# A change to a kernel

A Trainium2 kernel in raw Bass. Each change is traced through the code before it is run; then its result is given, and at the end why.

## The inputs

From the reference program:

~~~python
kernel_name = 'mk_gnn_resnorm_d2_gnn_r8_43d098'
~~~

The reference program's inputs, by name, type and shape:

~~~text
x: float32 [6250, 128]
src: int32 [100000]
dst: int32 [100000]
edge_attr_64: float32 [100000, 64]
edge_weight: float32 [100000]
L0_gnn_Wm: float32 [257, 128]
L0_gnn_bm: float32 [128]
L0_gnn_W1: float32 [256, 128]
L0_gnn_b1: float32 [128]
L0_gnn_W2: float32 [128, 128]
L0_gnn_b2: float32 [128]
L1_gnn_node_att_W: float32 [3, 128, 128]
L1_gnn_rel_att_W: float32 [3, 128, 128]
L1_gnn_rel_att_W1: float32 [3, 64, 128]
L1_gnn_rel_att_b1: float32 [3, 128]
L1_gnn_rel_att_W2: float32 [3, 128]
L1_gnn_rel_att_b2: float32 [3]
L1_gnn_node_fc_W: float32 [128, 128]
L1_gnn_node_fc_b: float32 [128]
L1_gnn_edge_fc_W: float32 [64, 64]
L1_gnn_edge_fc_b: float32 [64]
L1_gnn_out_fc_W: float32 [256, 128]
L1_gnn_out_fc_b: float32 [128]
L1_gnn_gate_W: float32 [128, 1]
L1_gnn_gate_b: float32 [1]
~~~

## The kernel

This version passes the check below. Parts that the changes do not touch are left out, as marked.

~~~python
from contextlib import ExitStack
import concourse.bass as bass
from concourse import mybir
F32 = mybir.dt.float32
I32 = mybir.dt.int32
BF16 = mybir.dt.bfloat16
F32R = mybir.dt.float32r
ALU = mybir.AluOpType
ACT = mybir.ActivationFunctionType
X = mybir.AxisListType.X
P = 128
N, E, D, DE, M = 6250, 100000, 128, 64, 3
NT = -(-E // P)
TC = -(-NT // P)
W = 32
JC = 8
JP = JC * P
GJ = 4
NG = 4
# ... lines 20 to 24 left out
NP = NBLK * P
ACCW = NP + W
# ... lines 27 to 32 left out
MAXIT = -(-(NT + -(-N // W)) // IJ)
# ... lines 34 to 41 left out
    def wait(self, n=None):
# ... lines 43 to 53 left out
def sems(nc, ctx, *names):
    return [ctx.enter_context(nc.semaphore(n)) for n in names]
def tensors(nc, ctx):
    def sb(name, shape, dt=F32):
        return ctx.enter_context(nc.sbuf_tensor(name, shape, dt))
    t = {}
    t["ident"] = sb("ident", [P, P])
    t["ones"] = sb("ones", [P, P])
    t["iota_w"] = sb("iota_w", [P, GJ, W])
# ... lines 63 to 68 left out
    t["hT"] = sb("hT", [P, ACCW])
    t["has_n"] = sb("has_n", [P, NBLK])
    t["gate_n"] = sb("gate_n", [P, NBLK])
    t["acc"] = sb("acc", [P, 4, ACCW])
    t["gate_col"] = sb("gate_col", [P, M, JP])
    t["att_col"] = sb("att_col", [P, JP])
    t["psum"] = [ctx.enter_context(nc.psum_tensor(f"bank{i}", [P, 512], F32)) for i in range(8)]
    return t
def region(nc, ctx, name, words):
    return Carve(ctx.enter_context(nc.sbuf_tensor(name, [P, words], F32))[:, :])
class Carve:
    def __init__(self, region):
        self.region, self.at = region, 0
    def __call__(self, cols, dt=F32, parts=P):
        words = cols if dt in (F32, I32) else -(-cols // 2)
        ap = self.region[0:parts, self.at:self.at + words]
        self.at += words
        assert self.at <= self.region.shape[1], self.at
        return ap if dt == F32 else ap.bitcast(dt)
def phase_tables(nc, t, i, d):
    with ExitStack() as ctx:
        (ld, ldw, cst, ch, stt, peS, peR, jr, peT, cpT, flat, back, pb, bcp, brow) = sems(
# ... lines 91 to 93 left out
        ldx = sems(nc, ctx, "a_x_even_loaded", "a_x_odd_loaded")
        bst = sems(nc, ctx, "a_b_even_stored", "a_b_odd_stored")
        ca = region(nc, ctx, "a_region", 12600)
# ... lines 97 to 101 left out
        accf = t["acc"][:, :, :].rearrange("p a b -> p (a b)")
# ... lines 103 to 115 left out
        zero = ca(M * P)
# ... lines 117 to 130 left out
        bank = t["psum"]
        ident, ones = t["ident"], t["ones"]
# ... lines 133 to 135 left out
        def _(pool):
            c = Count(pool, cst)
            c.add(nc.gpsimd.memset(ident[:, :], 0.0))
            c.add(nc.gpsimd.memset(ones[:, :], 1.0))
            c.wait()
            c.add(nc.gpsimd.affine_select(out=ident[:, :], in_=ident[:, :], compare_op=ALU.not_equal, fill=1.0,
# ... lines 142 to 146 left out
            c.add(nc.gpsimd.iota(t["iota_w"][:, :, :], [[0, GJ], [1, W]], base=0, channel_multiplier=0,
# ... lines 148 to 152 left out
            pool.wait_ge(ch, CH_TJ)
# ... lines 154 to 157 left out
        def _(sp):
# ... lines 159 to 169 left out
            sp.wait_ge(ch, CH_REC)
            sp.dma_start(d["tiles"].rearrange("(c p) w -> p c w", p=P), rec).then_inc(stt, 16)
            sp.dma_start(d["gates"][NT // IJ * IJ:TC * P, :], zero[0:TC * P - NT // IJ * IJ, :]).then_inc(flat, 16)
# ... lines 173 to 182 left out
            sp.wait_ge(ch, CH_FLAGS)
# ... lines 184 to 191 left out
            sp.wait_ge(ch, CH_BASE)
            sp.dma_start(d["base"].rearrange("(c p) -> c p", p=P), baseI).then_inc(back, 16)
            sp.wait_ge(back, 16)
# ... lines 195 to 200 left out
        def _(dve):
            c = Count(dve, ch)
# ... lines 203 to 226 left out
            c.add(nc.vector.memset(zero, 0.0))
# ... lines 228 to 242 left out
            c.link(nc.vector.scalar_tensor_tensor(base, tmp8, float(W), job[:, :, FIRST], ALU.mult, ALU.add))
            c.link(nc.vector.tensor_scalar(base, base, float(N), None, ALU.min))
            c.link(nc.vector.tensor_tensor(rel, job[:, :, DST:DST + P],
                                           base.unsqueeze(2).to_broadcast([P, JC, P]), ALU.subtract))
            c.link(nc.vector.tensor_scalar(valid, rel, 0.0, None, ALU.is_ge))
            c.link(nc.vector.scalar_tensor_tensor(valid, rel, float(W), valid, ALU.is_lt, ALU.mult))
# ... lines 249 to 258 left out
            assert c.n == CH_BASE
            for n, dst in enumerate((t["src_col"], t["rel_col"], t["end_col"])):
                for half in range(2):
                    dve.wait_ge(peT, 2 + 2 * n + half)
                    nc.vector.tensor_copy(dst[:, half * 512:half * 512 + 512],
                                          bank[2 + half][:, :]).then_inc(cpT, 1)
        @block.tensor
        def _(pe):
            pe.wait_ge(cst, 9)
            def product(c):
                pe.wait_ge(ldx[c % 2], 16 * (c // 2 + 1))
                if c:
                    pe.wait_ge(bcp, c)
                for b in range(CB):
                    o = bank[4 + b // 4][:, b % 4 * P:b % 4 * P + P]
                    last = nc.tensor.matmul(o, xr[c % 2][:, b * P:(b + 1) * P], ws, start=True, stop=True)
                last.then_inc(pb, 1)
            pe.wait_ge(ldw, 32)
            product(0)
            pe.wait_ge(ch, CH_KM)
            nc.tensor.matmul(bank[0][:, 0:TC], upper, km, start=True, stop=False)
            nc.tensor.matmul(bank[0][:, 0:TC], ones[:, :], kcum, start=False, stop=True)
            nc.tensor.matmul(bank[1][:, 0:1], ones[:, :], kall, start=True, stop=True).then_inc(peS, 1)
            pe.wait_ge(ch, CH_KM + 2)
            for k in range(TC):
                last = nc.tensor.matmul(bank[2 + k // 4][:, k % 4 * P:k % 4 * P + P],
                                        rec[:, k, START:START + 1].to_broadcast([P, P]), ident[:, :],
                                        start=True, stop=True)
            last.then_inc(peR, 1)
            for c in range(1, NCH):
                product(c)
            pe.wait_ge(ch, CH_FLAGS)
            nc.tensor.matmul(bank[0][0:JC, 0:P], base, ident[:, :], start=True, stop=True).then_inc(peT, 1)
            for n, field in enumerate((job[:, :, SRC:SRC + P], rel, relend)):
                for half in range(2):
                    if n:
                        pe.wait_ge(cpT, 2 * n - 1 + half)
                    for k in range(4):
                        last = nc.tensor.matmul(bank[2 + half][:, k * P:(k + 1) * P], field[:, half * 4 + k, :],
                                                ident[:, :], start=True, stop=True)
                    last.then_inc(peT, 1)
        @block.scalar
        def _(act):
            for c in range(NCH):
                act.wait_ge(pb, c + 1)
                if c >= 2:
                    act.wait_ge(bst[c % 2], 16 * (c // 2))
                nc.scalar.activation(bo[c % 2][:, 0:4 * P], bank[4][:, :], ACT.Copy)
                nc.scalar.activation(bo[c % 2][:, 4 * P:CN], bank[5][:, 0:CN - 4 * P], ACT.Copy).then_inc(bcp, 1)
CH_KM = 13
CH_REC = CH_KM + 3 + 1 + 5
CH_TJ = CH_REC + 2 + 2 + JC + 1
CH_FLAGS = CH_TJ + 12 + 5
CH_BASE = CH_FLAGS + 1
def group_bases(nc, t, eng_type, it, q):
    _, v = nc.values_load_multi_w_load_instructions(
        t["base_row"][0:1, bass.ds(it * IJ + q * GJ, GJ)], engines=[eng_type], min_val=0, max_val=N,
        skip_runtime_bounds_check_because="the table's entries are held to at most N when it is made")
    return v
def iterations(eng, t):
    return eng.value_load(t["nit"][0:1, 0:1], min_val=NT // IJ, max_val=MAXIT)
def gather_rows(nc, pool, t, table, idx, rows, idx_ready, slot_free, gathered, stored=None, ahead=False):
    nit = iterations(pool, t)
    def group(it, q):
        pool.wait_ge(idx_ready, it * NG + (q + 1))
        for sem, per in slot_free:
            pool.wait_ge(sem, it * (NG * per) + (q + 1) * per)
        if stored:
            pool.wait_ge(stored[q], it * 16 + 16)
        hold(pool)
        for j in range(GJ):
            s = q * GJ + j
            pool.indirect_dma_start(rows[:, s, :], None, table,
                                    bass.IndirectOffsetOnAxis(idx[:, s:s + 1], 0)).then_inc(gathered[q], 16)
    with pool.Fori(0, nit) as it:
        for q in range(NG):
            group(it, q)
    if ahead:
# ... lines 337 to 353 stand in the diff
        idx = ca(IJ, I32)
        rst = [ca(G4, BF16) for _ in range(NG)]
# ... lines 356 to 361 stand in the diff
        rt = [[ca(G4) for _ in range(M)] for _ in range(2)]
        gout = [cb(G4) for _ in range(2)]
        bf, b1, w2 = ca(M), ca(M), ca(M)
        w2m = ca(M * W)
        ww9 = cb(P, BF16)
        ones16 = cb(P, BF16)
        weT, w1, be = cb(2 * DE, parts=DE), cb(M * P, parts=DE), cb(1, parts=DE)
        start = cb(16)
        bank = t["psum"]
        p1b, p2b, p3b, tb, gb = bank[0:2], bank[2], bank[3], bank[4:7], bank[7]
        ident, ones = t["ident"], t["ones"]
        P3 = [p3b[:, h * 256:h * 256 + 256].rearrange("p (a j w) -> p a j w", a=2, j=GJ) for h in range(2)]
        block = ctx.enter_context(nc.Block())
        CREDIT = NG
# ... lines 376 to 382 stand in the diff
        def _(sp):
            sp.dma_start(weT[:, 0:DE], i["weT"]).then_inc(wld, 16)
            sp.dma_start(weT[:, DE:2 * DE], i["weT"]).then_inc(wld, 16)
            sp.dma_start(w1.rearrange("d (m f) -> d m f", m=M), i["w1"].rearrange("m d f -> d m f")).then_inc(wld, 16)
            sp.dma_start(be, i["be"]).then_inc(wld, 16)
            sp.dma_start(b1, i["b1T"]).then_inc(wld, 16)
            sp.dma_start(w2, i["w2T"]).then_inc(wld, 16)
            sp.wait_ge(zero, 2)
            sp.dma_start(ww9[0:9, :], d["ww9"]).then_inc(wld, 16)
            nit = iterations(sp, t)
            def load(it, q):
                s = q % NG
                at = (it * NG + q) * G4
                sp.wait_ge(scd, it * NG + (q + 1))
                hold(sp)
                sp.dma_start(rst[s], d["reset"][bass.ds(at, G4)].partition_broadcast(P)).then_inc(ld[s], 16)
                sp.wait_ge(p1, it * NG + (q + 1))
                hold(sp)
                sp.dma_start(w9[s][0:9, :], d["w9"][:, bass.ds(at, G4)]).then_inc(ld[s], 16)
                sp.wait_ge(es, it * NG + (q + 1))
                hold(sp)
                for half in range(2):
                    sp.dma_start(ea[s][half * DE:(half + 1) * DE, :],
                                 i["eaT"][bass.ds(it * NG + q, 1), :, :].rearrange("a d e -> (a d) e")
                                 ).then_inc(ld[s], 16)
            load(0, 0)
            load(0, 1)
            with sp.Fori(0, nit) as it:
                for q in range(NG):
                    load(it, q + 2)
                    sp.wait_ge(gc, it * NG + (q + 1 + CREDIT))
                    hold(sp)
                    store_gates(sp, d, gout[q % 2], it * NG + q, gst[q % 2])
            sp.wait_ge(wld, 7 * 16)
            sp.wait_ge(ld[1], nit * 64 + 64)
            hold(sp)
            for n in range(2):
                sp.wait_ge(gst[n], nit * 32 + 16)
            hold(sp)
        @block.tensor
        def _(pe):
            pe.wait_ge(wld, 7 * 16)
            nc.tensor.matmul(bank[0][:, 0:M * P], weT, w1, start=True, stop=True)
            for m in range(M):
                last = nc.tensor.matmul(bank[1][:, m:m + 1], w1[:, m * P:(m + 1) * P], be, start=True, stop=True)
            last.then_inc(pre, 1)
            pe.wait_ge(pre2, 1)
            nit = iterations(pe, t)
            def rows_in(it, q):
                s = q % NG
                pe.wait_ge(gat[s], it * 64 + 64 * (q // NG + 1))
                pe.wait_ge(ld[s], it * 64 + 64 * (q // NG + 1))
                pe.wait_ge(scd, it * NG + (q - 2 + 1 + CREDIT))
                b = p1b[q % 2]
                nc.tensor.matmul(b[:, :], ww9, w9[s], start=True, stop=False)
                for j in range(GJ):
                    last = nc.tensor.matmul(b[:, j * P:(j + 1) * P], rows[:, s * GJ + j, :], ident[:, :],
                                            start=False, stop=(j == GJ - 1))
                last.then_inc(p1, 1)
            def mlp(it, q):
                pe.wait_ge(es, it * NG + (q + 1 + CREDIT))
                for m in range(M):
                    if m < 2:
                        pe.wait_ge(ra, it * (2 * NG) + (2 * (q - 1 + CREDIT) + m + 1))
                    else:
                        pe.wait_ge(rd, it * NG + (q + CREDIT))
                    nc.tensor.matmul(tb[m][:, :], wfr[:, m * P:(m + 1) * P], ear[q % 2][:, :], start=True, stop=False)
                    nc.tensor.matmul(tb[m][:, :], wfr[:, (M + m) * P:(M + m + 1) * P], ear[q % 2][:, :],
                                     start=False, stop=True).then_inc(tm, 1)
            def rows_back(it, q):
                pe.wait_ge(scd, it * NG + (q + 1 + CREDIT))
                pe.wait_ge(st, it * NG + (q + CREDIT))
                for j in range(GJ):
                    last = nc.tensor.transpose(p2b[:, j * P:(j + 1) * P], scan[q % 2][:, j * P:(j + 1) * P],
                                               ident[:, :])
                last.then_inc(t2, 1)
            def dots(it, q):
                pe.wait_ge(ra, it * (2 * NG) + 2 * (q + 1 + CREDIT))
                pe.wait_ge(rd, it * NG + (q + 1 + CREDIT))
                pe.wait_ge(gc, it * NG + (q + CREDIT))
                for m in range(M):
                    last = nc.tensor.matmul(gb[m * W:(m + 1) * W, :], w2m[:, m * W:(m + 1) * W], rt[q % 2][m],
                                            start=True, stop=True)
                last.then_inc(dt, 1)
            def pick(it, q):
                pe.wait_ge(st, it * NG + (q + 1 + CREDIT))
# ... lines 469 to 476 stand in the diff
            mlp(0, 0)
            rows_back(0, 0)
            with pe.Fori(0, nit) as it:
                for q in range(NG):
                    rows_in(it, q + 1)
                    mlp(it, q + 1)
# ... lines 483 to 488 stand in the diff
            act.wait_ge(zero, 2)
            def relus(it, q):
                for m in range(2):
                    act.wait_ge(tm, it * (3 * NG) + (3 * (q + CREDIT) + m + 1))
                    if m == 0:
                        act.wait_ge(dt, it * NG + (q - 2 + 1 + CREDIT))
# ... lines 495 to 501 stand in the diff
            with act.Fori(0, nit) as it:
# ... lines 503 to 514 stand in the diff
            c.add(nc.vector.memset(scan[(NG - 1) % 2], -BIG))
            nc.vector.memset(t["acc"][:, 0:2, :], 0.0).then_inc(zero, 1)
            c.add(nc.vector.memset(ww9, 0.0))
            c.add(nc.vector.memset(ones16, 1.0))
            c.add(nc.vector.memset(w2m, 0.0))
            for q in range(NG - 1):
                c.add(nc.vector.memset(w9[q], 0.0))
            c.wait()
            nc.vector.memset(w9[NG - 1], 0.0).then_inc(zero, 1)
            nc.vector.tensor_copy(idx, t["src_col"][:, 0:IJ]).then_inc(idxr, NG)
            dve.wait_ge(pre, 1)
            c.link(nc.vector.tensor_copy(wfr[:, 0:M * P], bank[0][:, 0:M * P]))
            c.add(nc.vector.tensor_copy(w2m.rearrange("p (m w) -> p m w", m=M)[:, :, 0], w2))
            c.link(nc.vector.tensor_tensor(wfr[:, M * P:2 * M * P], bank[0][:, 0:M * P],
                                           wfr[:, 0:M * P].bitcast(F32), ALU.subtract))
            nc.vector.tensor_tensor(bf, bank[1][:, 0:M], b1, ALU.add).then_inc(pre2, 1)
            c.wait()
            nit = iterations(dve, t)
            iota = t["iota_w"][:, :, :]
            def ahead(it, q):
                s = q % NG
                g = it * NG
                again = q // NG
                col = it * IJ + q * GJ
                dve.wait_ge(ld[s], it * 64 + 64 * (again + 1))
                dve.wait_ge(tm, it * (3 * NG) + 3 * (q - 2 + 1 + CREDIT))
                nc.vector.tensor_copy(ear[q % 2][:, :], ea[s]).then_inc(hp, 1)
                dve.wait_ge(hp, g + (q + 1))
                nc.vector.tensor_tensor(ear[q % 2][DE:P, :], ea[s][DE:P, :], ear[q % 2][DE:P, :].bitcast(F32),
                                        ALU.subtract).then_inc(es, 1)
                dve.wait_ge(p1, g + (q + 1 + CREDIT))
                dve.wait_ge(t2, g + (q - 2 + 1 + CREDIT))
                dve.wait_ge(scd, g + (q + CREDIT))
                nc.vector.tensor_tensor_scan(scan[q % 2], rst[s], p1b[q % 2][:, :],
                                             scan[(q + 1) % 2][:, G4 - 1:G4], ALU.add, ALU.max).then_inc(scd, 1)
                dve.wait_ge(ex, g + (q + 1))
                rel = t["end_col"][:, bass.ds(col, GJ)].unsqueeze(2).to_broadcast([P, GJ, W])
                nc.vector.tensor_tensor(ends[s].rearrange("p (j w) -> p j w", j=GJ), iota, rel,
                                        ALU.is_equal).then_inc(ehd, 1)
                nc.vector.tensor_tensor(ends16[s].rearrange("p (j w) -> p j w", j=GJ), iota, rel,
                                        ALU.is_equal).then_inc(ehd, 1)
                dve.wait_ge(gat[s], it * 64 + 64 * (again + 1))
                hold(dve)
                nc.vector.tensor_copy(idx[:, s * GJ:(s + 1) * GJ],
                                      t["src_col"][:, bass.ds(col + IJ, GJ)]).then_inc(idxr, 1)
                dve.wait_ge(tm, it * (3 * NG) + 3 * (q + 1 + CREDIT))
                dve.wait_ge(dt, g + (q - 2 + 1 + CREDIT))
                nc.vector.tensor_scalar(rt[q % 2][2], tb[2][:, :], bf[:, 2:3], 0.0, ALU.add,
                                        ALU.max).then_inc(rd, 1)
            ahead(0, 0)
            with dve.Fori(0, nit) as it:
                for q in range(NG):
                    ahead(it, q + 1)
                    dve.wait_ge(dt, it * NG + (q + 1 + CREDIT))
                    dve.wait_ge(gst[q % 2], it * 32 + (16 * (q // 2) + 16))
                    nc.vector.tensor_copy(gout[q % 2][0:M * W, :], gb[0:M * W, :]).then_inc(gc, 1)
def hold(eng):
    eng.nop(nofuse=True)
def store_gates(sp, d, src, g, sem):
    sp.dma_start(d["gates"][bass.ds(g * GJ, GJ), :].rearrange("t (m e) -> m t e", m=M),
                 src[0:M * W:W, :].rearrange("m (t e) -> m t e", t=GJ)).then_inc(sem, 16)
def phase_softmax(nc, t, i, d, gates):
    heads = M if gates else 1
    with ExitStack() as ctx:
        (ld, gat, sg, tr, fs, cl, req, giv, xr, xd, done, ws, wl, tr2, tr2c, ch) = sems(
            nc, ctx, *[("c_" if gates else "e_") + n for n in (
                "loaded", "gathered", "sigmoid", "transposed", "flat_stored",
                "chunks_loaded", "carry_asked", "carry_given", "exp_asked", "exp_done", "head_done",
                "weights_stored",
                "weights_loaded", "back_transposed", "back_copied", "chain")])
        ca = region(nc, ctx, "c_region" if gates else "e_region", 11400)
        valid, keep, stop = ca(FLAT), ca(FLAT), ca(FLAT)
        never, reset, go = ca(FLAT), ca(FLAT), ca(FLAT)
        v, f, b, e = ca(FLAT), ca(FLAT), ca(FLAT), ca(FLAT)
        mins = ca(3)
        minrow = [ca(P, parts=1) for _ in range(3)]
        row = ca(P, parts=1)
        crow = ca(P + 1, parts=1)
        ccol = ca(1)
# ... lines 594 to 596 left out
        if gates:
            cb = Carve(t["acc"][:, 2:4, :].rearrange("p a b -> p (a b)"))
# ... lines 599 to 604 left out
        bank = t["psum"]
        ident, ones = t["ident"], t["ones"]
# ... lines 607 to 652 left out
        def _(pe):
            if not gates:
                for k in range(JC):
                    last = nc.tensor.transpose(bank[2 + k // 4][:, k % 4 * P:k % 4 * P + P],
                                               t["att_col"][:, k * P:(k + 1) * P], ident[:, :])
                last.then_inc(tr, 1)
            n = 0
            for k in (1, 2) if gates else (0, 1, 2):
                n += 1
                pe.wait_ge(req, n)
                nc.tensor.matmul(bank[0][0:1, 0:P], mins[:, k:k + 1], ident[:, :], start=True, stop=True
                                 ).then_inc(giv, 1)
            for m in range(heads):
                for last_state, off in (fwd, bwd) if gates else (fwd, bwd, fwd, bwd):
                    n += 1
                    pe.wait_ge(req, n)
                    nc.tensor.matmul(bank[0][0:1, 0:P], last_state, ident[:, :], start=True, stop=True
# ... lines 670 to 675 left out
            for m in range(heads):
                for half in range(2):
                    if m:
                        pe.wait_ge(tr2c, 2 * m - 1 + half)
                    for k in range(4):
                        last = nc.tensor.transpose(bank[2 + half][:, k * P:(k + 1) * P],
                                                   out[m][:, (half * 4 + k) * P:(half * 4 + k + 1) * P], ident[:, :])
                    last.then_inc(tr2, 1)
        @block.vector
        def _(dve):
            c = Count(dve, ch)
# ... lines 687 to 704 left out
            def carried(last, through, op0, op1, init, back):
# ... lines 706 to 708 left out
                if back:
# ... lines 710 to 739 left out
            for m in range(heads):
                for half in range(2):
                    dve.wait_ge(tr2, 2 * m + half + 1)
                    dst = t["gate_col"][:, m, :] if gates else t["att_col"][:, :]
                    nc.vector.tensor_copy(dst[:, half * 512:half * 512 + 512], bank[2 + half][:, :]).then_inc(tr2c, 1)
def layer_norm(c, act_ask, act_done, n, parts, mean, cen, sq, std, out, before_out=()):
# ... lines 746 to 750 left out
    for (a, z), view in parts:
        c.add(v.tensor_tensor(cen[:, a:z, :], view, mean[:, a:z].unsqueeze(2).to_broadcast([P, z - a, D]),
# ... lines 753 to 760 left out
    return v.tensor_tensor(out, cen, std.unsqueeze(2).to_broadcast([P, CB, D]), ALU.mult)
# ... lines 762 to 764 left out
def phase_nodes0(nc, t, i, d):
    with ExitStack() as ctx:
        (wld, xl, xrl, xb, xu, sA, sF, hsc, sH, sR, sO, ask, root, ln, sT, sTc, sh, shc, x1s, hst, eps_s, ch, chn) = sems(
# ... lines 768 to 772 left out
        ca = region(nc, ctx, "n_region", 12600)
        cb = Carve(t["acc"][:, 2:4, :].rearrange("p a b -> p (a b)"))
# ... lines 775 to 784 left out
        bank = t["psum"]
        ident, ones = t["ident"], t["ones"]
        acc = t["acc"]
# ... lines 788 to 791 left out
        def _(sp):
            for dst, src in ((wd, i["Wm"][0:D, :]), (w1a, i["W1"][0:D, :]), (w1b, i["W1"][D:2 * D, :]), (w2, i["W2"]),
                             (fc, i["fc"]), (bm, i["bm"]), (b1, i["b1"]), (fcb, i["fcb"]), (gw, i["gw"]),
                             (b2r, i["b2v"].partition_broadcast(P)), (fcbr, i["fcbrow"])):
                sp.dma_start(dst, src).then_inc(wld, 16)
# ... lines 797 to 813 left out
        def _(pool):
            for n, (s, per) in enumerate([(hst, 16), (x1s, 16), (shc, 4)]):
                nc.gpsimd.memset(start[:, n:n + 1], 0.0).then_inc(s, per)
            pool.wait_ge(wld, 11 * 16)
            with pool.Fori(0, NCH) as c:
                pool.wait_ge(xrl, c * 16 + 16)
                nc.gpsimd.tensor_tensor(xrow, xrow, b2r.unsqueeze(1).to_broadcast([P, CB, P]), ALU.add).then_inc(xb, 1)
        @block.tensor
        def _(pe):
            pe.wait_ge(wld, 11 * 16)
# ... lines 824 to 837 left out
            def out(c):
# ... lines 839 to 845 left out
                for k in range(CB):
                    last = nc.tensor.matmul(bank[5][:, SIDE + k:SIDE + k + 1], hasc[:, k * P:(k + 1) * P],
                                            ident[:, 0:1], start=True, stop=True)
                last.then_inc(sO, 1)
            def turn(c):
                pe.wait_ge(ln, c + 1)
                pe.wait_ge(shc, c * 4 + 4)
                for h, (a, z) in enumerate(HALVES):
                    for k in range(a, z):
                        last = nc.tensor.transpose(bank[6 + h][:, (k - a) * P:(k - a + 1) * P], x1[:, k, :], ident[:, :])
                last.then_inc(sT, 1)
# ... lines 857 to 873 left out
            with pe.Fori(0, NCH - 2) as c:
                hidden(c + 1)
                out(c + 1)
                turn(c)
# ... lines 878 to 881 left out
            turn(NCH - 2)
            h_of(NCH - 2)
            turn(NCH - 1)
            h_of(NCH - 1)
        @block.scalar
        def _(act):
            act.wait_ge(wld, 11 * 16)
# ... lines 889 to 896 left out
            def copy_x1(c):
                act.wait_ge(sT, c + 1)
                for h, (a, z) in enumerate(HALVES):
                    last = nc.scalar.activation(x1T[:, a * P:z * P], bank[6 + h][:, 0:(z - a) * P], ACT.Copy)
                last.then_inc(sTc, 1)
            def copy_h(c):
# ... lines 903 to 905 left out
                nc.scalar.activation(t["gate_n"][:, bass.ds(c * CB, CB)], bank[7][:, SIDE:SIDE + CB], ACT.Copy)
                for h, (a, z) in enumerate(HALVES):
                    nc.scalar.activation(hrow[:, a:z, :], blocks_view(bank[6 + h], a, z), ACT.Copy).then_inc(shc, 1)
# ... lines 909 to 911 left out
            def copy_has(c):
                act.wait_ge(sO, c)
                hold(act)
                nc.scalar.activation(hasc, acc[:, 1, bass.ds(c * CN, CN)], ACT.Copy).then_inc(hsc, 1)
# ... lines 916 to 927 left out
        def _(dve):
            nc.vector.memset(eps, EPS).then_inc(eps_s, 1)
            nc.vector.memset(t["hT"][:, NP:ACCW], 0.0).then_inc(eps_s, 1)
            nc.vector.memset(mean, 0.0).then_inc(ask, 1)
            dve.wait_ge(wld, 11 * 16)
            PER, PERN = 2, 1 + 5
            def aggregate(it):
                c = Count(dve, ch, it * PER)
                dve.wait_ge(sA, it + 1)
                for h in range(2):
                    at = it * CN + h * H
                    c.add(nc.vector.scalar_tensor_tensor(agg[:, h * H:(h + 1) * H], bank[h][:, 0:H], bm,
                                                         acc[:, 1, bass.ds(at, H)], ALU.add, ALU.mult))
                c.wait()
                nc.vector.tensor_tensor(agg, agg, acc[:, 0, bass.ds(it * CN, CN)], ALU.add).then_inc(sF, 1)
# ... lines 943 to 951 left out
                last.then_inc(xu, 1)
                dve.wait_ge(xu, it + 1)
                layer_norm(c, ask, root, it + 1, [((0, CB), v)], mean, cen, sq, std, x1,
                           before_out=[(x1s, it * 16 + 16), (sT, it)]).then_inc(ln, 1)
                assert c.n == PERN
            aggregate(0)
            norm(0)
            aggregate(1)
            with dve.Fori(0, NCH - 2) as c:
                norm(c + 1)
                aggregate(c + 2)
            norm(NCH - 1)
def one_hot(nc, t, table, col, out):
    rel = table[:, bass.ds(col, GJ)].unsqueeze(2).to_broadcast([P, GJ, W])
    return nc.vector.tensor_tensor(out, t["iota_w"][:, :, :], rel, ALU.is_equal)
def phase_scores(nc, t, i, d):
    with ExitStack() as ctx:
        (zero, idxr, tp, hc, wbr, wbs, gw, amd, acd, ohs, ats) = sems(nc, ctx, *["d_" + n for n in (
            "zeroed", "idx_ready", "transposed", "columns_copied", "weights_built", "sums_done",
            "products_done", "products_masked", "windows_added", "one_hot", "scores_stored")])
        gat = sems(nc, ctx, *[f"d_gathered{q}" for q in range(NG)])
        sst = sems(nc, ctx, *[f"d_rows_stored{q}" for q in range(NG)])
        ca = region(nc, ctx, "d_region", 9000)
        G4 = GJ * P
        rows = ca(IJ * P).rearrange("p (s f) -> p s f", f=P)
        idx = ca(IJ, I32)
        hs = [ca(G4) for _ in range(2)]
        oh = [ca(GJ * W).rearrange("p (j w) -> p j w", j=GJ) for _ in range(2)]
        wb = [ca(GJ * M * W).rearrange("p (j m w) -> p j m w", j=GJ, m=M) for _ in range(2)]
        am = [ca(GJ * W).rearrange("p (j w) -> p j w", j=GJ) for _ in range(2)]
        start = ca(16)
        bank = t["psum"]
        tb, sb, pb = bank[0:2], bank[2:4], bank[4:6]
        acc = t["acc"]
        block = ctx.enter_context(nc.Block())
        CREDIT = NG
        @block.gpsimd
        def _(pool):
            for n, (s, per) in enumerate([(tp, 1), (hc, 1), (wbr, 1), (wbs, 1), (gw, 1), (amd, 1), (acd, GJ), (ats, 1)] + [(s, 4) for s in sst]):
                nc.gpsimd.memset(start[:, n:n + 1], 0.0).then_inc(s, per * CREDIT)
            gather_rows(nc, pool, t, d["h"], idx, rows, idxr, [(tp, 1), (wbs, 1)], gat, sst)
        @block.sync
        def _(sp):
            nit = iterations(sp, t)
            with sp.Fori(0, nit) as it:
                for q in range(NG):
                    sp.wait_ge(gat[q], it * 64 + 64)
                    hold(sp)
                    sp.dma_start(d["hsp"][bass.ds(it * NG + q, 1), :, :].rearrange("a p n -> (a p) n"),
                                 rows[:, q * GJ:(q + 1) * GJ, :].rearrange("p s f -> p (s f)")).then_inc(sst[q], 16)
            for q in range(NG):
                sp.wait_ge(sst[q], nit * 16 + 16)
            hold(sp)
        @block.tensor
        def _(pe):
            nit = iterations(pe, t)
            with pe.Fori(0, nit) as it:
                for q in range(NG):
                    g = it * NG
                    base = group_bases(nc, t, mybir.EngineType.PE, it, q)
                    pe.wait_ge(gat[q], it * 64 + 64)
                    pe.wait_ge(hc, g + (q - 2 + 1 + CREDIT))
                    for j in range(GJ):
                        last = nc.tensor.transpose(tb[q % 2][:, j * P:(j + 1) * P], rows[:, q * GJ + j, :],
                                                   t["ident"][:, :])
                    last.then_inc(tp, 1)
                    pe.wait_ge(wbr, g + (q + 1 + CREDIT))
                    pe.wait_ge(acd, it * (NG * GJ) + (q - 2 + 1 + CREDIT) * GJ)
                    for j in range(GJ):
                        last = nc.tensor.matmul(sb[q % 2][:, j * M * W:(j + 1) * M * W], rows[:, q * GJ + j, :],
                                                wb[q % 2][:, j, :, :].rearrange("p m w -> p (m w)"),
                                                start=True, stop=True)
                    last.then_inc(wbs, 1)
                    pe.wait_ge(hc, g + (q + 1 + CREDIT))
                    pe.wait_ge(amd, g + (q - 2 + 1 + CREDIT))
                    for j in range(GJ):
                        last = nc.tensor.matmul(pb[q % 2][:, j * W:(j + 1) * W], hs[q % 2][:, j * P:(j + 1) * P],
                                                t["hT"][:, bass.ds(base[j], W)], start=True, stop=True)
# ... lines 1030 to 1035 stand in the diff
                    act.wait_ge(tp, it * NG + (q + 1 + CREDIT))
                    act.wait_ge(gw, it * NG + (q - 2 + 1 + CREDIT))
                    nc.scalar.activation(hs[q % 2], tb[q % 2][:, :], ACT.Copy).then_inc(hc, 1)
        @block.vector
# ... lines 1040 to 1047 stand in the diff
                dve.wait_ge(amd, g + (q - 2 + 1 + CREDIT))
                one_hot(nc, t, t["rel_col"], col, oh[q % 2]).then_inc(ohs, 1)
                dve.wait_ge(ohs, g + (q + 1))
                dve.wait_ge(wbs, g + (q - 2 + 1 + CREDIT))
                nc.vector.tensor_tensor(
                    wb[q % 2], oh[q % 2].unsqueeze(2).to_broadcast([P, GJ, M, W]),
                    t["gate_col"][:, :, bass.ds(col, GJ)].rearrange("p m j -> p j m").unsqueeze(3)
                    .to_broadcast([P, GJ, M, W]), ALU.mult).then_inc(wbr, 1)
            weights(0, 0)
            nit = iterations(dve, t)
            with dve.Fori(0, nit) as it:
                for q in range(NG):
                    g = it * NG
                    col = it * IJ + q * GJ
                    base = group_bases(nc, t, mybir.EngineType.DVE, it, q)
                    weights(it, q + 1)
                    dve.wait_ge(gat[q], it * 64 + 64)
                    hold(dve)
                    nc.vector.tensor_copy(idx[:, q * GJ:(q + 1) * GJ],
                                          t["src_col"][:, bass.ds(col + IJ, GJ)]).then_inc(idxr, 1)
                    dve.wait_ge(wbs, g + (q + 1 + CREDIT))
                    for j in range(GJ):
                        dve.wait_ge(acd, it * (NG * GJ) + ((q + CREDIT) * GJ + j))
                        w = acc[:, 1:1 + M, bass.ds(base[j], W)]
                        nc.vector.tensor_tensor(w, w, sb[q % 2][:, j * M * W:(j + 1) * M * W].rearrange(
                            "p (m w) -> p m w", m=M), ALU.add).then_inc(acd, 1)
                    dve.wait_ge(gw, g + (q + 1 + CREDIT))
                    dve.wait_ge(ats, g + (q - 2 + 1 + CREDIT))
                    nc.vector.tensor_tensor(am[q % 2], pb[q % 2][:, 0:GJ * W].rearrange("p (j w) -> p j w", j=GJ),
                                            oh[q % 2], ALU.mult).then_inc(amd, 1)
                    dve.wait_ge(amd, g + (q + 1 + CREDIT))
                    nc.vector.reduce_sum(t["att_col"][:, bass.ds(col, GJ)], am[q % 2], X).then_inc(ats, 1)
def phase_sums(nc, t, i, d):
    with ExitStack() as ctx:
        (ohs, war, ws, wc, wt, acd, zero) = sems(
            nc, ctx, "f_one_hot", "f_weights_built", "f_sums_done", "f_sums_copied", "f_sums_transposed",
            "f_windows_added", "f_zeroed")
        ld = sems(nc, ctx, *[f"f_rows_loaded{q}" for q in range(NG)])
        ca = region(nc, ctx, "f_region", 6000)
        G4 = GJ * P
        rows = [ca(G4) for _ in range(NG)]
        oh = [ca(GJ * W).rearrange("p (j w) -> p j w", j=GJ) for _ in range(NG)]
        wa = [ca(GJ * W).rearrange("p (j w) -> p j w", j=GJ) for _ in range(NG)]
        sums = [ca(P) for _ in range(2)]
        start = ca(16)
        bank = t["psum"]
        into = [t["acc"][:, 0, :], t["hT"][:, :]]
        block = ctx.enter_context(nc.Block())
        CREDIT = NG
        @block.sync
        def _(sp):
            nit = iterations(sp, t)
            with sp.Fori(0, nit) as it:
                for q in range(NG):
                    sp.wait_ge(ws, it * NG + (q + 1))
                    hold(sp)
                    sp.dma_start(rows[q], d["hsp"][bass.ds(it * NG + q, 1), :, :].rearrange("a p n -> (a p) n")
                                 ).then_inc(ld[q], 16)
            sp.wait_ge(ws, nit * NG + 1)
            hold(sp)
            sp.dma_start(rows[0], d["hsp"][0, :, :]).then_inc(ld[0], 16)
        @block.tensor
        def _(pe):
            nit = iterations(pe, t)
            def sum_rows(it, q):
                pe.wait_ge(ld[q % NG], it * 16 + 16 * (q // NG + 1))
                pe.wait_ge(war, it * NG + (q + 1 + CREDIT))
                pe.wait_ge(wc, it * NG + (q - 2 + 1 + CREDIT))
                for j in range(GJ):
                    last = nc.tensor.matmul(bank[q % 2][j * W:(j + 1) * W, 0:P], wa[q % NG][:, j, :],
                                            rows[q % NG][:, j * P:(j + 1) * P], start=True, stop=True)
                last.then_inc(ws, 1)
            sum_rows(0, 0)
            with pe.Fori(0, nit) as it:
                for q in range(NG):
                    g = it * NG
                    sum_rows(it, q + 1)
                    pe.wait_ge(wc, g + (q + 1 + CREDIT))
                    pe.wait_ge(acd, it * (NG * GJ) + (q - 2 + 1 + CREDIT) * GJ)
                    nc.tensor.transpose(bank[2 + q % 2][:, 0:P], sums[q % 2], t["ident"][:, :]).then_inc(wt, 1)
        @block.scalar
        def _(act):
            nit = iterations(act, t)
            with act.Fori(0, nit) as it:
                for q in range(NG):
                    act.wait_ge(ws, it * NG + (q + 1 + CREDIT))
                    act.wait_ge(wt, it * NG + (q - 2 + 1 + CREDIT))
                    nc.scalar.activation(sums[q % 2], bank[q % 2][:, 0:P], ACT.Copy).then_inc(wc, 1)
        @block.gpsimd
        def _(pool):
            for n, (s, per) in enumerate([(ohs, 1), (war, 1), (ws, 1), (wc, 1), (wt, 1), (acd, GJ)]):
                nc.gpsimd.memset(start[:, n:n + 1], 0.0).then_inc(s, per * CREDIT)
            nit = iterations(pool, t)
            def weights(it, q):
                pool.wait_ge(ohs, it * NG + (q + 1 + CREDIT))
                pool.wait_ge(ws, it * NG + (q - NG + 1 + CREDIT))
                nc.gpsimd.tensor_tensor(
                    wa[q % NG], oh[q % NG],
                    t["att_col"][:, bass.ds(it * IJ + q * GJ, GJ)].unsqueeze(2).to_broadcast([P, GJ, W]),
# ... lines 1147 to 1152 left out
        def _(dve):
            nc.vector.memset(t["hT"][:, :], 0.0).then_inc(zero, 1)
            dve.wait_ge(zero, 1)
# ... lines 1156 to 1158 left out
            with dve.Fori(0, nit) as it:
                for q in range(NG):
# ... lines 1161 to 1164 left out
                    for j in range(GJ):
                        dve.wait_ge(acd, it * (NG * GJ) + ((q + CREDIT) * GJ + j - 1))
                        w = into[j % 2][:, bass.ds(base[j], W)]
                        nc.vector.tensor_tensor(w, w, bank[2 + q % 2][:, j * W:(j + 1) * W], ALU.add).then_inc(acd, 1)
def phase_nodes1(nc, t, i, d, out):
    with ExitStack() as ctx:
        (wld, wp, wc, gs, cf, hl, xl, su, sr, sT, su_v, mx, mxc, ask, root, ln, ost, eps_s, ch) = sems(
# ... lines 1172 to 1175 left out
        ca = region(nc, ctx, "g_region", 12600)
# ... lines 1177 to 1187 left out
        bank = t["psum"]
        ident = t["ident"]
        acc = t["acc"]
# ... lines 1191 to 1193 left out
        def _(sp):
            for dst, src in ((att.rearrange("p (m f) -> p m f", m=M), i["attT"].rearrange("m j d -> j m d")),
# ... lines 1196 to 1198 left out
                sp.dma_start(dst, src).then_inc(wld, 16)
# ... lines 1200 to 1209 left out
        def _(pe):
            pe.wait_ge(wld, 6 * 16)
# ... lines 1212 to 1218 left out
            with pe.Fori(0, NCH) as c:
                pe.wait_ge(sr, c + 1)
                for s in range(2):
                    nc.tensor.matmul(bank[1 + s][:, 0:H], w[0], t["hT"][:, bass.ds(c * CN + s * H, H)],
                                     start=True, stop=False)
                    for k in range(1 + M):
                        last = nc.tensor.matmul(bank[1 + s][:, 0:H], w[k], acc[:, k, bass.ds(c * CN + s * H, H)],
# ... lines 1226 to 1229 left out
                for s, (a, z) in enumerate(HALVES):
                    for k in range(a, z):
                        last = nc.tensor.transpose(bank[3 + s][:, (k - a) * P:(k - a + 1) * P], u[:, k * P:(k + 1) * P],
                                                   ident[:, :])
                last.then_inc(sT, 1)
        @block.scalar
        def _(act):
            act.wait_ge(wld, 6 * 16)
            nc.scalar.activation(gate, t["gate_n"][:, :], ACT.Sigmoid, bias=gb).then_inc(gs, 1)
            act.wait_ge(wp, 1)
            for k in range(1 + M):
                nc.scalar.activation(w[k], bank[0][:, k * P:(k + 1) * P], ACT.Copy, scale=1.0 / 3.0).then_inc(wc, 1)
# ... lines 1242 to 1250 left out
        def _(pool):
# ... lines 1252 to 1254 left out
            with pool.Fori(0, NCH) as c:
# ... lines 1256 to 1259 left out
                cc.add(nc.gpsimd.tensor_tensor(rest, h, chh[:, bass.ds(c * CB, CB)].unsqueeze(2)
                                               .to_broadcast([P, CB, P]), ALU.mult))
                cc.add(nc.gpsimd.tensor_tensor(x1, x1, cx[:, bass.ds(c * CB, CB)].unsqueeze(2)
                                               .to_broadcast([P, CB, P]), ALU.mult))
# ... lines 1264 to 1266 left out
        def _(dve):
            nc.vector.memset(eps, EPS).then_inc(eps_s, 1)
            dve.wait_ge(gs, 1)
            c0 = Count(dve, ch)
# ... lines 1271 to 1276 left out
            with dve.Fori(0, NCH) as it:
                c = Count(dve, ch, it * PER + PRE)
                dve.wait_ge(sT, it + 2)
                dve.wait_ge(mx, it + 2)
                for s, (a, z) in enumerate(HALVES):
                    c.add(nc.vector.tensor_tensor(v[:, a:z, :], blocks_view(bank[3 + s], a, z),
                                                  cu[:, bass.ds(it * CB + a, z - a)].unsqueeze(2)
                                                  .to_broadcast([P, z - a, P]), ALU.mult))
# ... lines 1285 to 1341 left out
~~~

## The check

Each version is built for the chip and then run in the instruction-level simulator with its race detector on. The run must end, and the outputs must be finite and agree with the reference within bounds. A version can fail by a data race, a semaphore race, a deadlock, NaN or inf, wrong values, a read of memory that it has not written, or a refusal by the build. The simulator fills memory that was never written with NaN and refuses most reads of bytes that still belong to an earlier tile. The race detector takes semaphore waits and drains, with what follows from them, as order. Queue order serves between TensorE's matmuls and transposes, except in the row-tile case below; on another engine it does not order a compute instruction's write after an earlier compute instruction's read, whatever the distance. It also counts as data races, when nothing orders them, two engines on one PSUM bank and 32-partition quadrant, reads included; two matmuls from different row tiles of one tiling mode into one bank and quadrant; and two Pool instructions in which different Q7 cores both read or both write the same 16 partitions, the cores being counted from each operand's start partition. A wait on an engine's compute instruction covers its earlier compute instructions. Most reads of SBUF or PSUM bytes last written under another tensor's name are refused, padding included.

## Change 1, to the kernel above

~~~diff
--- before.py
+++ after.py
@@ -337,17 +337,17 @@
         group(nit, 0)
 def phase_layer0(nc, t, i, d):
     with ExitStack() as ctx:
-        (wld, pre, pre2, zero, idxr, p1, scd, t2, ehd, st, ex, acd, es, tm, ra, rd, dt, gc, hp, ch) = sems(
+        (wld, pre, pre2, zero, idxr, p1, scd, t2, ehd, st, pk, pkc, ex, acd, es, tm, ra, rd, dt, gc, hp, ch) = sems(
             nc, ctx, "b_weights_loaded", "b_fold_product", "b_fold_copied", "b_zeroed", "b_idx_ready",
             "b_transposed_in", "b_scanned", "b_transposed_back", "b_ends_built", "b_back_copied",
-            "b_ends_picked", "b_windows_written", "b_features_split", "b_mlp_product", "b_relu_act",
+            "b_ends_picked", "b_picked_copied", "b_picked_turned", "b_windows_written", "b_features_split", "b_mlp_product", "b_relu_act",
             "b_relu_dve", "b_dots_done", "b_gates_copied", "b_high_parts", "b_chain")
         gat = sems(nc, ctx, *[f"b_gathered{q}" for q in range(NG)])
         ld = sems(nc, ctx, *[f"b_edge_data_loaded{q}" for q in range(NG)])
         gst = sems(nc, ctx, *[f"b_gates_stored{q}" for q in range(2)])
         wfr = ctx.enter_context(nc.sbuf_tensor("b_wf", [P, 2 * M * P], F32R))
         ear = [ctx.enter_context(nc.sbuf_tensor(f"b_ea{q}", [P, GJ * P], F32R)) for q in range(2)]
-        ca = region(nc, ctx, "b_region", 10800)
+        ca = region(nc, ctx, "b_region", 11056)
         cb = Carve(t["acc"][:, 2:4, :].rearrange("p a b -> p (a b)"))
         G4 = GJ * P
         rows = ca(IJ * P).rearrange("p (s f) -> p s f", f=P)
@@ -356,6 +356,7 @@
         w9 = [cb(G4, BF16) for _ in range(NG)]
         scan = [ca(G4) for _ in range(2)]
         back = [ca(G4) for _ in range(2)]
+        picked = [ca(P) for _ in range(2)]
         ends = [ca(GJ * W) for _ in range(NG)]
         ends16 = [ca(GJ * W, BF16) for _ in range(NG)]
         ea = [cb(G4) for _ in range(NG)]
@@ -376,7 +377,8 @@
         @block.gpsimd
         def _(pool):
             for n, (s, per) in enumerate([(scd, 1), (p1, 1), (t2, 1), (ex, 1), (st, 1), (acd, GJ), (rd, 1), (dt, 1),
-                                          (ra, 2), (tm, M), (gc, 1), (es, 1), (gst[0], 4), (gst[1], 4)]):
+                                          (ra, 2), (tm, M), (gc, 1), (es, 1), (gst[0], 4), (gst[1], 4),
+                                          (pk, 1), (pkc, 1)]):
                 nc.gpsimd.memset(start[:, n:n + 1], 0.0).then_inc(s, per * CREDIT)
             gather_rows(nc, pool, t, d["B"], idx, rows, idxr, [(p1, 1)], gat, ahead=True)
         @block.sync
@@ -469,8 +471,13 @@
                 pe.wait_ge(ehd, it * (2 * NG) + 2 * (q + 1))
                 pe.wait_ge(acd, it * (NG * GJ) + (q - 2 + 1 + CREDIT) * GJ)
                 for j in range(GJ):
-                    nc.tensor.matmul(P3[q % 2][:, 0, j, :], back[q % 2][:, j * P:(j + 1) * P],
-                                     ends[q][:, j * W:(j + 1) * W], start=True, stop=True)
+                    last = nc.tensor.matmul(P3[q % 2][j * W:(j + 1) * W, 0, :, :].rearrange("p j w -> p (j w)"),
+                                            ends[q][:, j * W:(j + 1) * W], back[q % 2][:, j * P:(j + 1) * P],
+                                            start=True, stop=True)
+                last.then_inc(pk, 1)
+            def turn(it, q):
+                pe.wait_ge(pkc, it * NG + (q + 1 + CREDIT))
+                nc.tensor.transpose(P3[q % 2][:, 0, :, :].rearrange("p j w -> p (j w)"), picked[q % 2], ident[:, :])
                 nc.tensor.matmul(P3[q % 2][:, 1, :, :].rearrange("p j w -> p (j w)"), ones16, ends16[q],
                                  start=True, stop=True).then_inc(ex, 1)
             rows_in(0, 0)
@@ -483,6 +490,7 @@
                     dots(it, q)
                     pick(it, q)
                     rows_back(it, q + 1)
+                    turn(it, q)
         @block.scalar
         def _(act):
             nit = iterations(act, t)
@@ -495,7 +503,7 @@
                     nc.scalar.activation(rt[q % 2][m], tb[m][:, :], ACT.Relu, bias=bf[:, m:m + 1]).then_inc(ra, 1)
             def copy_back(it, q):
                 act.wait_ge(t2, it * NG + (q + 1 + CREDIT))
-                act.wait_ge(ex, it * NG + (q - 2 + 1 + CREDIT))
+                act.wait_ge(pk, it * NG + (q - 2 + 1 + CREDIT))
                 nc.scalar.activation(back[q % 2], p2b[:, :], ACT.Copy).then_inc(st, 1)
             relus(0, 0)
             copy_back(0, 0)
@@ -503,12 +511,16 @@
                 for q in range(NG):
                     base = group_bases(nc, t, mybir.EngineType.Activation, it, q)
                     relus(it, q + 1)
+                    act.wait_ge(pk, it * NG + (q + 1 + CREDIT))
+                    act.wait_ge(ex, it * NG + (q - 2 + 1 + CREDIT))
+                    nc.scalar.activation(picked[q % 2], P3[q % 2][:, 0, :, :].rearrange("p j w -> p (j w)"),
+                                         ACT.Copy).then_inc(pkc, 1)
+                    copy_back(it, q + 1)
                     act.wait_ge(ex, it * NG + (q + 1 + CREDIT))
                     for j in range(GJ):
                         act.wait_ge(acd, it * (NG * GJ) + ((q + CREDIT) * GJ + j))
                         nc.scalar.activation(t["acc"][:, 0:2, bass.ds(base[j], W)], P3[q % 2][:, :, j, :],
                                              ACT.Copy).then_inc(acd, 1)
-                    copy_back(it, q + 1)
         @block.vector
         def _(dve):
             c = Count(dve, ch)
@@ -1030,6 +1042,10 @@
                     last.then_inc(gw, 1)
         @block.scalar
         def _(act):
+            act.wait_ge(zero, 1)
+            for k in range(2, 1 + M):
+                nc.scalar.activation(acc[:, k, :], t["att_col"][:, 0:1].to_broadcast([P, ACCW]), ACT.Copy
+                                     ).then_inc(zero, 1)
             nit = iterations(act, t)
             with act.Fori(0, nit) as it:
                 for q in range(NG):
@@ -1040,8 +1056,9 @@
         def _(dve):
             nc.vector.tensor_copy(idx, t["src_col"][:, 0:IJ]).then_inc(idxr, NG)
             nc.vector.memset(t["att_col"][:, :], 0.0).then_inc(zero, 1)
-            nc.vector.memset(acc[:, :, :], 0.0).then_inc(zero, 1)
-            dve.wait_ge(zero, 2)
+            for k in range(2):
+                nc.vector.memset(acc[:, k, :], 0.0).then_inc(zero, 1)
+            dve.wait_ge(zero, 5)
             def weights(it, q):
                 g = it * NG
                 col = it * IJ + q * GJ
~~~

### Trace

1. The hunks in order.
 - `phase_layer0` gains semaphores `pk` and `pkc`. `b_region` goes from 10800 to 11056 words.
 - New `picked`: two [128,128] fp32 buffers.
 - The pool's credit list gains `(pk, 1), (pkc, 1)`.
 - `pick` now puts four M=32 matmuls into partitions `j*W:(j+1)*W` of bank 3 and increments `pk`. A new `turn` transposes `picked` into the same columns, then writes the counts and increments `ex`.
 - The PE loop calls `turn(it, q)` after `rows_back(it, q + 1)`.
 - `copy_back` waits on `pk` instead of `ex`.
 - The ACT loop gains the `picked` copy, and `copy_back(it, q + 1)` moves ahead of the four window writes.
 - `phase_scores`: ACT zeroes `acc` rows 2 and 3, DVE rows 0 and 1, and DVE waits for `zero` at 5.

2. Sizes. `picked` is 2 × 128 = 256 words and the region grows by 256, so the Carve assertion holds as before. Layer 0 now holds 11056 + 768 (`wfr`) + 1024 (`ear`) = 12848 words, 248 words above the 12600 of `a_region`. Lines 63 to 68 of the persistent tensors are left out, so the whole total cannot be formed and nothing is concluded from it. The credit list had 14 entries and now has 16, so n ends at 15, inside `start = cb(16)`.

3. Is the new `pick` legal and right? `P3[q % 2][j*W:(j+1)*W, 0, :, :]` is 32 partitions by 128 columns, 512 bytes within one bank, starting at 0, 32, 64 or 96. lhsT is [128,32] and rhs [128,128], giving out[w,f] = sum over e of ends[e,w]·back[e,f]. All four use K=128, so there is one row tile and four column tiles. Stacked, the result is [(j w), f]. `turn` transposes it to [f, (j w)], which is the old layout. Each group is a single `start=True, stop=True` matmul, so clearing the bits of a bank and quadrant disturbs no open accumulation. The values are as before.

4. Can the new waits block one another? For q: `pick(q)` needs st ≥ q+5, given by `copy_back(q)`, which ACT ran one step earlier (or before the loop). ACT's `picked` copy needs pk ≥ q+5. `copy_back(q+1)` needs t2 ≥ q+6, and `rows_back(q+1)` comes before `turn(q)` on PE. `turn(q)` needs pkc ≥ q+5, already given. The windows need ex ≥ q+5. No cycle appears, and at q=0 the credits of 4 cover `ex` ≥ 3 and `pk` ≥ 3.

5. Are `picked` and `back` reused safely? `picked[q%2]` is rewritten after `ex` ≥ q-1+CREDIT, so `turn(q-2)` has read it. `back[(q+1)%2]` is rewritten after `pk` for `pick(q-1)`, its last reader since `turn` does not read `back`. Both close on those waits.

6. Bank 3 carries both halves: `P3 = [p3b[:, h * 256:h * 256 + 256]...`. A half is 1 KiB, so `P3[0]` and `P3[1]` lie in one bank and in all four quadrants. The Trainium skill's PSUM page says two engines on one bank × quadrant collide even at disjoint columns. So what keeps `pick(q+1)` on PE away from the window reads of q on ACT?

7. Before the change, ACT ran the windows of q and then `copy_back(q+1)`. `pick(q+1)` waits `st` ≥ q+2+CREDIT, which is that `copy_back`, so the wait covered the earlier window reads on the same engine.

8. After the change, ACT runs `picked` copy q, `copy_back(q+1)`, then the windows of q. Thus `st` reaches q+2+CREDIT before any window read of q. With q=0: `copy_back(1)` brings st to 6, and `pick(1)` asks st ≥ 6. Its `acd` wait is `acd` ≥ (q-2+1+CREDIT)·GJ with its own q=1, that is 4·4 = 16, which is the pool's credit alone. The windows of 0 bring acd from 16 to 20, and nothing here asks for 20.

9. Does some other PE wait between `turn(0)` and `pick(1)` close it? On PE the order is `rows_in(2)`, `mlp(2)`, `dots(1)`, `pick(1)`.
 - `rows_in(2)` waits `gat[2]`, `ld[2]` and scd ≥ 5. None comes from ACT's windows: gathers follow `p1` and `idxr`, loads follow `scd`, `p1` and `es`.
 - `mlp(2)` waits es ≥ 7, ra ≥ 11 and 12, and rd ≥ 6. The `ra` counts are those of `relus(1)`, which ACT runs before the windows of 0.
 - `dots(1)` waits ra ≥ 12, rd ≥ 6 and gc ≥ 5. `gc` comes from DVE after `dt` and the gate stores.
 - `pick(1)` also waits ehd ≥ 4, from DVE's `ahead(1)`, whose `ex` wait is 2 and is met by credit.
 None reaches an `acd` increment of window 0, nor an ACT instruction after it: `relus(2)` is not required.

10. The reverse order does not hold either: the windows of 0 wait for `ex` ≥ 5 from `turn(0)`, and `acd`. Neither waits for `pick(1)`, and `pick(1)` does not wait for them. A middle trip is the same pair: `pick(2)` asks acd ≥ 20, meaning the windows of 0, while the windows of 1 may still be reading. The last q of a trip meets `pick` of the next trip's q=0, which asks acd ≥ 12 + 16·it, with it the next trip's number. That again leaves out the latest four reads.

11. Other bank-3 pairs: the `picked` copy of q+1 follows the windows of q on ACT itself, and `turn(q+1)` waits for that copy, so `turn` is ordered. `pick(q)` against the `picked` copy of q is closed by `pk` and `pkc`. Only `pick(q+1)` against the windows of q is open.

12. `phase_scores`: ACT waits zero ≥ 1, the `att_col` memset, since DVE's three memsets complete in queue order and ACT's own increments follow. DVE waits 5 = 1 + 2 + 2, before any later write to `att_col` or add to `acc`. The source is a zeroed column, broadcast to [128, ACCW]; ACT writes SBUF legally. This part is in order.

13. Weighing: arithmetic, credits and the scores phase hold. Moving `copy_back` removed the only order between PE's next `pick` and ACT's window reads in bank 3. It is missing from the first trip on, whatever the timing, so the race detector should report a PSUM bank conflict between PE and ACT. The space total remains a small unknown.

Verdict before the run: it fails with a data race (chance of passing: 5 in 100).

### Result

The version failed with a data race.

~~~text
PsumBankConflict: PSUM bank conflict (core 0): PE WRITE(bank3) and the earlier Activation READ(bank3) both use PSUM bank 3, partitions 0-31, and nothing orders them: the earlier instruction is Activation instruction #25 and engine PE is only synchronized with Activation instructions through #21.
Prior Instruction I-1098 : ACT Activation out=[dt.float32@acc_set:R[Activation_tmp_1096][[25216, 128], [6304, 2], [1, 32]]] in=[dt.float32@bank3_set+96:[[512, 128], [128, 2], [1, 32]], 0, 1, 0] func=ActivationFunctionType.Copy  update:S[b_windows_written]++1
Current Instruction I-882 :  PE Matmult wait:S[b_windows_written]>=R[PE_tmp_879] out=[dt.float32@bank3_set+256:[[512, 32], [1, 128]]] in=[dt.float32@b_region_set+4624:[[11056, 128], [1, 128]], dt.float32@b_region_set+5520:[[11056, 128], [1, 32]]] start_tensor_calc=True stop_tensor_calc=True tile_size=(128, 32) tile_position=(0, 0) 
~~~

## Trying a fix

Steps 6 to 8 found it: the write at `bank3_set+256` is `pick(1)`, the read at `+96` is the last window of 0 (#25), and PE is ordered only through #21. `pick(q)` must wait for the windows of q-1, which keeps the moved `copy_back`.

~~~diff
--- before.py
+++ after.py
@@ -470,5 +470,5 @@
                 pe.wait_ge(st, it * NG + (q + 1 + CREDIT))
                 pe.wait_ge(ehd, it * (2 * NG) + 2 * (q + 1))
-                pe.wait_ge(acd, it * (NG * GJ) + (q - 2 + 1 + CREDIT) * GJ)
+                pe.wait_ge(acd, it * (NG * GJ) + (q + CREDIT) * GJ)
                 for j in range(GJ):
                     last = nc.tensor.matmul(P3[q % 2][j * W:(j + 1) * W, 0, :, :].rearrange("p j w -> p (j w)"),
~~~

`pick(1)` now asks acd ≥ 20, all four windows of 0; a later trip's q=0 asks 16·it + 16. Those windows need `turn(q)`, `rows_back(q+1)` and `mlp(q+1)`, all ahead of `pick(q+1)` on PE, so no cycle forms. At the start the credit of 16 suffices. No space is added. The remaining risk is a later fault in the `phase_scores` zeroing or in a left-out line, which the first message could have hidden. Chance of passing: 92 in 100.

The patched version passed the check.

The run confirms that the new `acd` count closes the reported pair and that no further fault shows in the check; the patched version was not run on a chip. The patch cures the fault. It gives up the overlap of `pick(q+1)` with the windows of q, so the earlier `copy_back` no longer lets `pick` start before them. No hunk of the change was tested alone. By the printed code, moving `copy_back(it, q + 1)` back behind the windows would restore the old order too; that was not run.

## Why change 1 failed

The rule comes from the check and the Trainium skill's PSUM page: two engines that access one bank and quadrant at the same time collide even at disjoint columns, and the check reports such a pair when nothing orders it. In the passing kernel `copy_back(it, q + 1)` stood after the windows, so the `st` wait of the next `pick` covered them.

By that page an overlap on a chip raises `PSUM_COLLISION` and can spoil the reads; whether the two overlap in time there is not run.

The trace in hindsight. The verdict before the run was right. Steps 6 to 10 decided it: the shared bank, the moved `copy_back`, and `acd` ≥ 16 against the 20 needed. At q=0 of the second trip the same gap is 28 against 32.

Step 2 left the space total open because of left-out lines; the build shows that it fits. Step 12's zeroing and step 5's reuse of `back` stand unchanged in the patched version, which the check accepts.

To carry over. When an instruction whose semaphore another engine waits on is moved earlier in its queue, list the reads and writes it no longer follows, and check that each is still ordered against the accesses which that wait used to hold back. In PSUM compare them by bank and quadrant, reads against reads included, not by column half; in SBUF, for compute instructions of two engines, compare the bytes, where at least one of the two must be a write.
